# A change to a kernel

A Trainium2 kernel in Tile for eight cores. Each change is traced through the code before it is run; then its result is given, and at the end why.

## The inputs

From the reference program:

~~~python
kernel_name = 'mk_sandwich_d1_jaxref_r4_c7c149'
~~~

The reference program's inputs, by name, type and shape, before any split over the cores:

~~~text
L0_attn_x: bfloat16 [2, 4096, 256]
L0_attn_rms_w: bfloat16 [256]
L0_attn_W_in: bfloat16 [256, 1024]
L0_attn_conv_w: bfloat16 [512, 1, 4]
L0_attn_conv_b: bfloat16 [512]
L0_attn_W_x: bfloat16 [512, 544]
L0_attn_W_dt: bfloat16 [512, 512]
L0_attn_A_log: bfloat16 [512, 16]
L0_attn_W_out: bfloat16 [512, 256]
L0_ffn_router_w1: bfloat16 [256, 128]
L0_ffn_router_w2: bfloat16 [128, 16]
L0_ffn_w1: bfloat16 [16, 256, 512]
L0_ffn_w2: bfloat16 [16, 256, 512]
L0_ffn_w3: bfloat16 [16, 512, 256]
~~~

## The kernel

This version passes the check below. Parts that the changes do not touch are left out, as marked.

~~~python
import numpy as np
import concourse.bass as bass
from concourse import mybir
from concourse.kernels.custom_comms.mesh import tile_mesh_allgather_device, tile_mesh_alltoall_device
BF = mybir.dt.bfloat16
F = mybir.dt.float32
U32 = mybir.dt.uint32
AL = mybir.AluOpType
ACT = mybir.ActivationFunctionType
# ... lines 10 to 20 stand in the diff
def _tables():
    p = np.arange(128)
    e, R, s = p // 64, (p // 8) % 8, p % 8
    b = R // 4
    L = p // 32
    same = (L[:, None] == L[None, :])
    tri = same & (p[:, None] < p[None, :])
    spread = np.zeros((128, 128))
    spread[0:4, :] = (np.arange(4)[:, None] == L[None, :])
    k = np.array([[i for i in range(NP) if OF[i] <= 128 * s_ < OF[i] + NS[i]][0] for s_ in range(8)])[s]
    of, n = np.array(OF)[k], np.array(NS)[k]
    cst = np.zeros((128, 8), np.float32)
    cst[:, 0] = 8 * of + R * n + (128 * s - of)
    cst[:, 1] = b * 4096 + 4 * of + (R % 4) * n + (128 * s - of)
    cst[:, 2] = L * 64
    cst[:, 3] = L * 64 + 64
    mats = np.concatenate([np.eye(128), same, tri, spread], 1).astype(np.float32)
    r = np.arange(8)
    pc = np.zeros((8, 40), np.float32)
    pc[:, 0] = (r % 4 != 0)
    for c in range(8):
        for R_ in range(8):
            for e_ in range(2):
                for mine in range(2):
                    pc[c, 8 + (R_ * 2 + e_) * 2 + mine] = (R_, e_) < (c, mine)
    return cst, mats, pc
def kernel(tc, ins, outs):
    nc = tc.nc
    V, S, P, T = nc.vector, nc.scalar, nc.gpsimd, nc.tensor
    I = {k.replace("L0_attn_", "").replace("L0_ffn_", ""): v for k, v in ins.items()}
    out = outs[0]
    cst_np, mats_np, pc_np = _tables()
    cst_d = nc.inline_tensor(cst_np, name="cst_tab")
    mats_d = nc.inline_tensor(mats_np, name="mats_tab")
    pc_d = nc.inline_tensor(pc_np, name="pc_tab")
    pid = nc.sync.partition_id()
    bq = nc.s_assert_within(pid >> 2, 0, 1)
    base1 = nc.sync.snap(pid * 128 + bq * 3584)
    hoff = nc.s_assert_within(nc.sync.snap(pid * 128 + bq * 3584 - ((pid + 7) >> 3) * 3), 0, 8000)
    xf = I["x"][:, :, :].rearrange("b t d -> (b t) d")
    with tc.sbuf_pool(name="c", bufs=1) as C, tc.tile_pool(name="ps", bufs=1, space=bass.MemoryType.PSUM) as PS, \
         tc.tile_pool(name="dr", bufs=1, space=bass.MemoryType.DRAM) as D, \
         tc.sbuf_pool(name="sm", bufs=1) as SM:
# ... lines 64 to 86 stand in the diff
        rmsw = C.tile([128, 2], BF, name="rmsw")
        nc.sync.dma_start(rmsw[:], I["rms_w"][:].rearrange("(k p) -> p k", p=128))
        pc = C.tile([128, 40], F, name="pc")
        nc.sync.dma_start(pc[:], pc_d[bass.ds(pid, 1), :].to_broadcast([128, 40]))
        nc.sync.dma_start(cw[:], I["conv_w"][:, :, :].rearrange("(j p) o k -> p j (o k)", p=128))
        base2 = nc.sync.snap(pid * 256 + bq * 3072)
        def piece_base(k):
            return (base1 if NS[k] == 128 else base2) + 4 * OF[k]
        def load_x(k):
            o, n = OF[k] // 128, NS[k]
            nc.sync.dma_start(xa[:, o:o + n // 128], xf[bass.ds(piece_base(k), n), :].rearrange("(h p) d -> p h d", p=128))
        cb = C.tile([128, 4], BF, name="cb")
        nc.sync.dma_start(cb[:], I["conv_b"][:].rearrange("(j p) -> p j", p=128))
        load_x(1)
        for k in range(1, NP):
            nc.sync.dma_start(xh[3 * k - 3:3 * k, 1], xf[bass.ds(piece_base(k) - 3, 3), :])
        nc.sync.dma_start(wbc[:], I["W_x"][:, 512:544].rearrange("(j p) m -> p j m", p=128))
        ala = C.tile([64, 16], BF, name="ala")
        for j in range(4):
            o = nc.sync.snap(pid * 16 + j * 128)
            nc.sync.dma_start(ala[16 * j:16 * j + 16, :], I["A_log"][:, :][bass.ds(o, 16), :])
        for k in range(2, NP):
            load_x(k)
        wout = C.tile([128, 4, 256], BF, name="wout")
        rw1 = C.tile([128, 2, 128], BF, name="rw1")
        rw2 = C.tile([128, 16], BF, name="rw2")
        cst = C.tile([128, 8], F, name="cst")
        def late_loads():
            nc.sync.dma_start(wout[:], I["W_out"][:, :].rearrange("(j p) m -> p j m", p=128))
            nc.sync.dma_start(rw1[:], I["router_w1"][:, :].rearrange("(k p) m -> p k m", p=128))
            nc.sync.dma_start(rw2[:], I["router_w2"][:, :])
            nc.sync.dma_start(cst[:], cst_d[:, :])
        negh = C.tile([128, 16], F, name="negh")
        V.memset(negh[:], -0.5)
        mv = C.tile([128, 10, 2], F, name="mv")
        V.memset(mv[:], 1.0)
        rr = C.tile([128, 10], F, name="rr")
        ss = C.tile([128, 10], F, name="ss")
        nm = C.tile([128, 10], F, name="nm")
        sel = C.tile([128, 2, 8, 128], BF, name="sel")
        sel1 = C.tile([64, 8, 8], F, name="sel1")
        nA = C.tile([128, 8], F, name="nA")
        ysel = C.tile([128, 8, 2, 128], BF, name="ysel")
        nmask = C.tile([128, 16], F, name="nmask")
        V.memset(sel[:], 0.0)
        V.memset(ysel[:], 0.0)
        P.memset(sel1[:], 1.0)
        P.affine_select(sel1[:], sel1[:], pattern=[[-8, 8], [-1, 8]], compare_op=AL.is_equal, fill=0.0, base=0, channel_multiplier=1)
        P.memset(nmask[:], 1.0)
        P.affine_select(nmask[:], nmask[:], pattern=[[-8, 16]], compare_op=AL.is_ge, fill=0.0, base=0, channel_multiplier=1)
        P.affine_select(nmask[:], nmask[:], pattern=[[8, 16]], compare_op=AL.is_ge, fill=0.0, base=7, channel_multiplier=-1)
        V.tensor_copy(sel[0:64, 0].rearrange("c j (n d) -> c j n d", d=8), sel1[:].unsqueeze(2).to_broadcast([64, 8, 16, 8]))
        identb = C.tile([128, 128], BF, name="identb")
        V.tensor_copy(identb[:], ident)
        V.tensor_copy(sel[64:128, 1], sel[0:64, 0])
        def bn(dst, src, n):
            st = SM.tile([128, 6], F, name="st", tag="st", bufs=6)
            V.bn_stats(st[:n], src)
            V.bn_aggr(dst, st[:n])
        def col(i):
            return i + 1 if i else 0
        va = SM.tile([128, 10], F, name="va")
        def scales(c0, n):
            v_, m_ = va[:, c0:c0 + n], mv[:, c0:c0 + n, 1]
            r_, s_ = rr[:, c0:c0 + n], ss[:, c0:c0 + n]
            V.tensor_scalar(v_, m_, EPS, None, AL.add)
            P.tensor_tensor(r_, v_, negh[:, 0:n], AL.pow)
            yield
            V.tensor_tensor(v_, r_, r_, AL.mult)
            V.tensor_tensor(v_, v_, m_, AL.mult)
            V.tensor_scalar(v_, v_, EPS, None, AL.add)
            P.tensor_tensor(v_, v_, negh[:, 0:n], AL.pow)
            yield
            V.tensor_tensor(s_, v_, r_, AL.mult)
            V.scalar_tensor_tensor(nm[:, c0:c0 + n], mv[:, c0:c0 + n, 0], -1.0, s_, AL.mult, AL.mult)
        cwf = C.tile([128, 4, 4], F, name="cwf")
        rmsf = C.tile([128, 2], F, name="rmsf")
        rmsm = C.tile([128, 2], F, name="rmsm")
        cbf = C.tile([128, 4], F, name="cbf")
        diag = C.tile([128, 4, 4, 128], BF, name="diag")
# ... lines 167 to 181 stand in the diff
        bn(mv[:, 0, :], xa[:, 0, :], 128)
        bn(mv[0:3, 1, :], xh[0:3, 0], 3)
        g = scales(0, 2)
        next(g)
        V.tensor_copy(rmsf[:], rmsw[:])
        V.tensor_scalar(rmsm[:], rmsf[:], pc[:, 0:1], None, AL.mult)
        next(g)
        V.tensor_copy(cwf[:], cw[:])
# ... lines 190 to 209 stand in the diff
            for j in range(8):
                T.matmul(pa[:, j, :], sel[0:64, 0, j, :], ala[:], start=True, stop=True)
            am = C.tile([128, 8, 16], F, name="am")
            V.tensor_tensor(am[:], pa[:], nmask[:].unsqueeze(1).to_broadcast([128, 8, 16]), AL.mult)
            V.tensor_reduce(nA[:], am[:], AX.X, AL.add)
            pt = PS.tile([128, 8, 64], BF, name="pt", tag="mb", bufs=1)
            for j in range(8):
                T.transpose(pt[:, j, :], sel[0:64, 0, j, :], identb[0:64, 0:64])
            V.tensor_copy(ysel[:, :, 0, 0:64], pt[:])
            V.tensor_copy(ysel[:, :, 1, 64:128], pt[:])
        hlast = C.tile([128, 8, 2], BF, name="hlast")
        lg = C.tile([16, 1024], F, name="lg")
        xalld = D.tile([8192, 256], BF, name="xalld")
        outf = out[:, :, :].rearrange("b t d -> (b t) d")
        st_ = {}
        def front(k):
            n, i0 = NS[k], OF[k] // 128
            nt = n // 128
            first = k == 0
            xn = W.tile([128, nt, 256], F, name="xn", tag="xn", bufs=2)
            for h in range(nt):
                c = col(i0 + h)
                if first:
# ... lines 233 to 260 stand in the diff
                m = 0
                for xx in (xhi, xlo):
                    for kt in range(2):
                        T.matmul(dst, win[:, kt, j * 128:j * 128 + 128], xx[:, kt, lo:hi], start=(m == 0), stop=(m == 3))
                        m += 1
            def pre(j):
                pm = mm("pm")
                w_in(pm[:, 0:n + 3], j, 0, n + 3)
                return pm
            def hi_(j, pm):
                S.copy(ph_[:, j, 0:n + 3], pm[:, 0:n + 3])
            def lo_(j, pm):
                V.tensor_tensor(pl_[:, j, 0:n + 3], pm[:, 0:n + 3], ph_[:, j, 0:n + 3], AL.subtract)
            def conv(jj):
                pm = mm("cv")
                for j2 in range(2):
                    j = jj * 2 + j2
                    m = 0
                    for xx in (ph_, pl_):
                        for t in range(4):
                            T.matmul(pm[:, j2 * n:j2 * n + n], diag[:, j, t, :], xx[:, j, t:t + n], start=(m == 0), stop=(m == 7))
                            m += 1
                return pm
            def silu(jj, pm):
                for j2 in range(2):
                    j = jj * 2 + j2
                    S.activation(xs[:, j, :], pm[:, j2 * n:j2 * n + n], ACT.Silu, bias=cbf[:, j:j + 1])
            def split(jj):
                j = slice(2 * jj, 2 * jj + 2)
                (V if first else P).tensor_tensor(xsl[:, j, :], xs[:, j, :], xsh[:, j, :], AL.subtract)
            def xshc(jj):
                j = slice(2 * jj, 2 * jj + 2)
                (V.tensor_copy if first else S.copy)(xsh[:, j, :], xs[:, j, :])
            def res(jj):
                pm = mm("rs")
# ... lines 296 to 303 stand in the diff
                    j = jj * 2 + j2
                    m = 0
                    for xx in (xsh, xsl):
                        for kt in range(4):
                            T.matmul(pm[:, j2 * n:j2 * n + n], wc[:, kt, j * 128:j * 128 + 128], xx[:, kt, :], start=(m == 0), stop=(m == 7))
                            m += 1
                return pm
            def dta(jj, pm):
# ... lines 312 to 354 stand in the diff
                for kt in range(4):
# ... lines 356 to 384 stand in the diff
            n = NS[k]
            bd, bcd = st_[k]
            bb = W.tile([128, 8 * n], BF, name="bb", tag="bb", bufs=2)
            cc = W.tile([128, 8 * n], BF, name="cc", tag="cc", bufs=2)
            dts = W.tile([128, 4 * n], BF, name="dts", tag="dts", bufs=2)
            for b in range(2):
                nc.sync.dma_start(dts[64 * b:64 * b + 64, :], bd[0, :, 4 * b:4 * b + 4].rearrange("c r t -> c (r t)"))
            nc.sync.dma_start(bb[:], bcd[0:16].rearrange("n r t -> n (r t)").unsqueeze(1).to_broadcast([16, 8, 8 * n]))
            kk[k] = (bb, cc, dts)
        def load_cc(k):
            n = NS[k]
            nc.sync.dma_start(kk[k][1][:], st_[k][1][16:32].rearrange("n r t -> n (r t)").unsqueeze(1).to_broadcast([16, 8, 8 * n]))
        def load_dx(s):
            k, j = s
# ... lines 399 to 405 stand in the diff
                load_cc(k)
# ... lines 407 to 421 stand in the diff
        def scan(s, b):
# ... lines 423 to 429 stand in the diff
            k, j = s
            if k < NP - 1:
# ... lines 432 to 438 stand in the diff
            L = 4 * NS[k]
            if j == 0:
                st_["yp", k] = [PS.tile([128, 512], F, name=f"yp{b}", tag=f"yp{b}", bufs=1) for b in range(2)]
            yp = st_["yp", k]
            nq = L // 512
            for b in range(2):
                for q in range(nq):
                    T.matmul(yp[b][:], ysel[:, j, q, :], hcs[s][:, b * L + q * 512:b * L + q * 512 + 512],
                             start=(j == 0 and q == 0), stop=(j == 7 and q == nq - 1))
        def ycopy(k):
            n = NS[k]
            y64 = W.tile([64, 8, n], F, name="y64", tag="y64", bufs=1)
            w = 512 // n
            for b in range(2):
                for q in range(4 * n // 512):
                    r = 4 * b + w * q
                    S.copy(y64[:, r:r + w, :], st_["yp", k][b][64 * q:64 * q + 64, :].rearrange("p (a t) -> p a t", a=w))
            st_["y64", k] = y64
        def ysend(k):
            n = NS[k]
            yr = W.tile([128, 4, n], F, name="yr", tag="yr", bufs=1)
            tile_mesh_alltoall_device(tc, yr[:], st_["y64", k][:], "R (j a) S t -> S (R a) j t", sizes={"j": 4}, replica_groups=G8, stream="b")
            st_["y", k] = yr
        def ln_rstd(src, tag):
            m2 = SM.tile([128, 2], F, name="m2", tag="m2" + tag, bufs=4)
            bn(m2[:], src, 128)
            r2 = SM.tile([128, 1], F, name="r2", tag="r2" + tag, bufs=4)
            V.tensor_scalar(r2[:], m2[:, 1:2], EPS, None, AL.add)
            P.tensor_tensor(r2[:], r2[:], negh[:, 0:1], AL.pow)
            return m2, r2
        copies = []
        def back(k):
# ... lines 471 to 485 stand in the diff
            nb = SM.tile([128, 2], F, name="nbb", tag="nbb", bufs=2)
# ... lines 487 to 493 stand in the diff
                V.tensor_scalar(r2[:, 0:nt], m2[:, 0:nt, 1], EPS, None, AL.add)
                P.tensor_tensor(r2[:, 0:nt], r2[:, 0:nt], negh[:, 0:nt], AL.pow)
            def norm(dst, src, m2, r2, nb):
                if last:
                    for h in range(nt):
                        V.tensor_scalar(dst[:, h, :], src[:, h, :], m2[:, h, 0:1], r2[:, h:h + 1], AL.subtract, AL.mult)
                    return
                V.scalar_tensor_tensor(nb[:, 0:nt], m2[:, 0:nt, 0], -1.0, r2[:, 0:nt], AL.mult, AL.mult)
# ... lines 502 to 563 stand in the diff
                    return None
            return g
        def drain(g):
            while g is not None:
                g = step(g)
# ... lines 569 to 575 stand in the diff
            for _ in scales(2, 8):
                yield
            yield
            for _ in halo(1):
                yield
        h0 = halo(0)
        f0 = front(0)
        f0 = step(f0)
        h0 = step(h0)
        mkwc(0)
        f0 = step(f0)
        h0 = step(h0)
        V.tensor_copy(cbf[:], cb[:])
        h0 = step(h0)
        f0 = step(f0)
        f0 = step(f0)
        mkdiag(1)
        f0 = step(f0)
        mkwc(1)
        f0 = step(f0)
        mkdiag(2)
        f0 = step(f0)
        mkdiag(3)
        f0 = step(f0)
        mkwc(2)
# ... lines 601 to 650 stand in the diff
            if prev is not None:
                mul_c(prev)
                if prev[1] in HC_POOL:
                    delayed.append(prev)
# ... lines 655 to 680 stand in the diff
        W = wpool.__enter__()
        w1 = W.tile([128, 2, 2, 512], BF, name="w1")
        w2 = W.tile([128, 2, 2, 512], BF, name="w2")
        w3 = W.tile([128, 2, 4, 256], BF, name="w3")
        lgd = D.tile([8, 2, 1024], F, name="lgd")
        tile_mesh_alltoall_device(tc, lgd[:], lg[:], "R (S e) t -> S R e t", replica_groups=G8, stream="a")
        lt = W.tile([128, 128], F, name="lt")
        for e in range(2):
            (nc.sync if e else S).dma_start(lt[64 * e:64 * e + 64, :], lgd[:, e, :].rearrange("r (s f) -> r s f", s=8))
        for e in range(2):
            nc.sync.dma_start(w1[:, e], I["w1"][e].rearrange("(k p) f -> p k f", p=128))
            nc.sync.dma_start(w2[:, e], I["w2"][e].rearrange("(k p) f -> p k f", p=128))
            nc.sync.dma_start(w3[:, e], I["w3"][e].rearrange("(k p) f -> p k f", p=128))
        dat = W.tile([128, 136], F, name="dat")
        idx = W.tile([128, 64], U32, name="idx")
        io = W.tile([128, 256], F, name="io")
        P.iota(io[:], pattern=[[1, 256]], base=0, channel_multiplier=0, allow_small_or_imprecise_dtypes=True)
        iop = W.tile([128, 2], F, name="iop")
        P.iota(iop[:], pattern=[[128, 2]], base=0, channel_multiplier=1, allow_small_or_imprecise_dtypes=True)
        V.tensor_copy(dat[:, 129:131], cst[:, 0:2])
        cand = W.tile([4, 512], F, name="cand")
        lws = [lt]
        for i in range(8):
            V.max(dat[:, 8 * i:8 * i + 8], lws[i][:])
            if i == 0:
                nc.sync.dma_start(cand[:, 0:256], dat[:, 0:8])
            if i < 7:
                lw = W.tile([128, 128], F, name=f"lw{i}")
                V.match_replace(lw[:], dat[:, 8 * i:8 * i + 8], lws[i][:], -3.0e38)
                lws.append(lw)
        pv = mm("pv")
        T.transpose(pv[0:64, 0:128], dat[:, 0:64], ident)
        m8 = W.tile([64, 4, 8], F, name="m8")
        for l in range(4):
            V.max(m8[:, l, :], pv[0:64, 32 * l:32 * l + 32])
        for l in range(4):
            (S if l % 2 else nc.sync).dma_start(cand[l:l + 1, 256:320], m8[8:16, l, :])
            (S if l % 2 else nc.sync).dma_start(cand[l:l + 1, 320:512], m8[16:64, l, 0:4])
        for i in range(8):
            V.max_index(idx[:, 8 * i:8 * i + 8], dat[:, 8 * i:8 * i + 8], lws[i][:])
        V.tensor_copy(dat[:, 64:128], idx[:])
        t64 = W.tile([4, 64], F, name="t64")
        for i in range(8):
            V.max(t64[:, 8 * i:8 * i + 8], cand[:])
            if i < 7:
                V.match_replace(cand[:], t64[:, 8 * i:8 * i + 8], cand[:], -3.0e38)
        ps_ = mm("ps_")
        T.matmul(ps_[:, 0:64], spread[0:4, :], t64[:], start=True, stop=True)
        thr = W.tile([128, 1], F, name="thr")
        V.tensor_copy(thr[:], ps_[:, 63:64])
        V.tensor_scalar(dat[:, 131:132], ps_[:, 0:1], -1.0, None, AL.mult)
# ... lines 732 to 739 left out
        pc_ = mm("pc_")
        T.matmul(pc_[:, 0:1], tri, cnt[:], start=True, stop=True)
# ... lines 742 to 745 left out
        p1 = W.tile([128, 256], F, name="p1")
        t1 = W.tile([128, 256], F, name="t1")
        V.tensor_scalar(t1[:], io[:], dat[:, 128:129], None, AL.is_ge)
        V.scalar_tensor_tensor(p1[:], io[:], en[:], t1[:], AL.is_lt, AL.mult)
        pz = mm("pz")
        T.matmul(pz[:, 0:1], same, zp[:], start=True, stop=True)
        rd = W.tile([128, 1], F, name="rd")
        V.scalar_tensor_tensor(rd[:], pz[:, 0:1], 1e-9, se[:], AL.mult, AL.add)
# ... lines 754 to 759 left out
        for e in range(2):
            pg = mm("pg")
            T.matmul(pg[:, 0:133], p1[:, e * 128:e * 128 + 128], dat[:, 0:133], start=True, stop=True)
# ... lines 763 to 765 left out
            V.scalar_tensor_tensor(j1[:], io[:, 0:64], rs[:, 0:1], pg[:, 64:128], AL.is_equal, AL.mult, accum_out=rs[:, 2:3])
            V.tensor_scalar(idg[:, e:e + 1], pg[:, 129:130], rs[:, 2:3], None, AL.add)
            P.indirect_dma_start(out=xg[:, e, :], out_offset=None, in_=xalld[:],
# ... lines 769 to 771 left out
            V.scalar_tensor_tensor(j1[:], io[:, 0:64], rs[:, 0:1], pg[:, 0:64], AL.is_equal, AL.mult, accum_out=rs[:, 1:2])
# ... lines 773 to 775 left out
            V.tensor_tensor(wgt[:, e:e + 1], rs[:, 3:4], zz[:, 1:2], AL.mult)
# ... lines 777 to 779 left out
        for e in range(2):
            xl = W.tile([128, 256], F, name="xl", tag="xl", bufs=2)
            m2, r2 = ln_rstd(xg[:, e, :], "c")
            V.tensor_scalar(xl[:], xg[:, e, :], m2[:, 0:1], r2[:], AL.subtract, AL.mult)
            pt = mm("pt2")
            for kt in range(2):
                T.transpose(pt[:, kt * 128:kt * 128 + 128], xl[:, kt * 128:kt * 128 + 128], ident)
            xT = W.tile([128, 2, 128], BF, name="xT", tag="xT", bufs=2)
            V.tensor_copy(xT[:], pt[:, 0:256].rearrange("p (k t) -> p k t", k=2))
            g1 = mm("g1")
            g2 = mm("g2")
            for f in range(4):
                for kt in range(2):
                    T.matmul(g1[:, f * 128:f * 128 + 128], w1[:, e, kt, f * 128:f * 128 + 128], xT[:, kt, :], start=(kt == 0), stop=(kt == 1))
            for f in range(4):
                for kt in range(2):
                    T.matmul(g2[:, f * 128:f * 128 + 128], w2[:, e, kt, f * 128:f * 128 + 128], xT[:, kt, :], start=(kt == 0), stop=(kt == 1))
            ga = W.tile([128, 512], F, name="ga", tag="ga", bufs=2)
            S.activation(ga[:], g1[:], ACT.Silu)
            gv = W.tile([128, 4, 128], BF, name="gv", tag="gv", bufs=2)
            V.tensor_tensor(gv[:].rearrange("p f t -> p (f t)"), ga[:], g2[:], AL.mult)
            pe = mm("pe")
            for f in range(4):
                T.matmul(pe[:, 0:256], gv[:, f, :], w3[:, e, f, :], start=(f == 0), stop=(f == 3))
            V.tensor_scalar(rows[:, e, :], pe[:, 0:256], wgt[:, e:e + 1], None, AL.mult)
# ... lines 805 to 808 left out
        pi = mm("pi")
        for e in range(2):
            T.matmul(pi[:, e * 128:e * 128 + 128], idb[:, e, :], ident, start=True, stop=True)
# ... lines 812 to 819 left out
        dup = mm("dup")
        for e in range(2):
            n = 0
            for R in range(8):
                for e2 in range(2):
                    c = (R * 2 + e2) * 2 + e
                    T.matmul(dup[:, e:e + 1], mt[:, R, e2, e * 128:e * 128 + 128], pcb[:, c:c + 1], start=(n == 0), stop=(n == 15))
                    n += 1
        V.scalar_tensor_tensor(ido[:], dup[:, 0:2], 65536.0, ido[:], AL.mult, AL.add)
# ... lines 829 to 832 left out
        its = []
        for R in range(8):
            for e in range(2):
                it = W.tile([128, 1], U32, name=f"it{R}{e}")
                V.tensor_copy(it[:], ido8[:, R, e:e + 1])
                its.append(it)
        fin = [W.tile([128, 256], BF, name=f"fin{e}") for e in range(2)]
        scat = []
        for e in range(2):
            pf = mm("pf")
            n = 0
            for R in range(8):
                for e2 in range(2):
                    T.matmul(pf[:, 0:256], mt[:, R, e2, e * 128:e * 128 + 128], rows8[:, R, e2, :], start=(n == 0), stop=(n == 15))
                    n += 1
            cf = W.tile([128, 256], F, name="cf", tag="cf", bufs=2)
            S.copy(cf[:], pf[:, 0:256])
            m2, r2 = ln_rstd(cf[:], "d")
            V.tensor_scalar(cf[:], cf[:], m2[:, 0:1], r2[:], AL.subtract, AL.mult)
# ... lines 852 to 854 left out
            for R in range(8):
                sc = P.indirect_dma_start(out=outf, out_offset=bass.IndirectOffsetOnAxis(ap=its[R * 2 + e][:], axis=0), in_=fin8[:, R, :], in_offset=None,
# ... lines 857 to 861 left out
                scat.append(sc)
        wpool.__exit__(None, None, None)
~~~

## The check

Each version is built for the chip and then run in the instruction-level simulator with its race detector on. The run must end, and the outputs must be finite and agree with the reference within bounds. A version can fail by a data race, a semaphore race, a deadlock, NaN or inf, wrong values, a read of memory that it has not written, or a refusal by the build. The simulator fills memory that was never written with NaN and refuses most reads of bytes that still belong to an earlier tile. Tile gives a tile its slot at its first write; tiles of one tag take their slots in the order in which the code first writes them, while other ready work may be reordered; a deadlock over slots is found when the kernel is built.

## Change 1, to the kernel above

~~~diff
--- before.py
+++ after.py
@@ -10,11 +10,12 @@
 AX = mybir.AxisListType
 ET = mybir.EngineType
 G8 = [list(range(8))]
-NS = [128, 256, 256, 256, 128]
-OF = [0, 128, 384, 640, 896]
+NS = [128, 128, 256, 256, 128, 128]
+OF = [0, 128, 256, 512, 768, 896]
 NP = len(NS)
 EPS = 1e-5
 HC_POOL = (2, 5)
+LAG = 2.6
 def input_shard_spec():
     ax = ("core_a", "core_b", "hbm")
     return {"L0_ffn_w1": (ax, None, None), "L0_ffn_w2": (ax, None, None), "L0_ffn_w3": (ax, None, None)}
@@ -64,23 +65,23 @@
         wpool = tc.sbuf_pool(name="w", bufs=1)
         W = wpool.__enter__()
         def mm(name="mm"):
-            return PS.tile([128, 512], F, name=name, tag="mm", bufs=2)
+            return PS.tile([128, 512], F, name=name, tag="mm", bufs=3)
         def mb(name="mb"):
             return PS.tile([128, 512], F, name=name, tag="mb", bufs=1)
         order = tc.manual_schedule(engines={ET.PE, ET.Activation, ET.DVE, ET.Pool, ET.SP})
         order.__enter__()
         xa = C.tile([128, 8, 256], BF, name="xa")
-        xh = C.tile([12, 2, 256], BF, name="xh")
+        xh = C.tile([15, 2, 256], BF, name="xh")
         nc.sync.dma_start(xa[:, 0], xf[bass.ds(base1, 128), :])
         nc.sync.dma_start(xh[0:3, 0], xf[bass.ds(hoff, 3), :])
         mats = C.tile([128, 4, 128], F, name="mats")
         S.dma_start(mats[:], mats_d[:, :].rearrange("p (a m) -> p a m", a=4))
         ident, same, tri, spread = (mats[:, i, :] for i in range(4))
-        wxf = W.tile([128, 4, 512], BF, name="wxf", tag="u", bufs=3)
+        wxf = W.tile([128, 4, 512], BF, name="wxf", tag="dx", bufs=5)
         S.dma_start(wxf[:], I["W_x"][:, 0:512].rearrange("(j p) m -> p j m", p=128))
         win = C.tile([128, 2, 1024], BF, name="win")
         S.dma_start(win[:], I["W_in"][:, :].rearrange("(k p) m -> p k m", p=128))
-        wdt = W.tile([128, 4, 512], BF, name="wdt", tag="u", bufs=3)
+        wdt = W.tile([128, 4, 512], BF, name="wdt", tag="dx", bufs=5)
         S.dma_start(wdt[:], I["W_dt"][:, :].rearrange("(j p) m -> p j m", p=128))
         wbc = C.tile([128, 4, 32], BF, name="wbc")
         cw = C.tile([128, 4, 4], BF, name="cw")
@@ -167,15 +168,15 @@
         def mkdiag(j):
             for t in range(4):
                 V.tensor_scalar(diag[:, j, t, :], identb[:], cwf[:, j, t:t + 1], None, AL.mult)
-        wxt = W.tile([128, 4, 512], BF, name="wxt", tag="u", bufs=3)
+        wxt = W.tile([128, 4, 512], BF, name="wxt", tag="dx", bufs=5)
         for kt in range(4):
-            pt = PS.tile([128, 512], BF, name="ptx", tag="dp", bufs=3)
+            pt = PS.tile([128, 512], BF, name="ptx", tag="dp", bufs=2)
             for j in range(4):
                 T.transpose(pt[:, j * 128:j * 128 + 128], wxf[:, j, kt * 128:kt * 128 + 128], identb[:])
             S.copy(wxt[:, kt, :], pt[:])
         wc = C.tile([128, 4, 512], BF, name="wc")
         def mkwc(j):
-            pt = PS.tile([128, 512], F, name="pwc", tag="dp", bufs=3)
+            pt = PS.tile([128, 512], F, name="pwc", tag="dp", bufs=2)
             for kt in range(4):
                 T.matmul(pt[:], wxt[:, kt, j * 128:j * 128 + 128], wdt[:, kt, :], start=(kt == 0), stop=(kt == 3))
             S.copy(wc[:, j, :], pt[:])
@@ -190,20 +191,20 @@
         mkdiag(0)
         for _ in g:
             pass
-        hal = C.tile([128, 2, 15], F, name="hal")
+        hal = C.tile([128, 2, 18], F, name="hal")
         def halo(w):
-            n, p0 = (3, 0) if w == 0 else (12, 3)
+            n, p0 = (3, 0) if w == 0 else (15, 3)
             c = 1 if w == 0 else 9
-            xnh = C.tile([12, 256], F, name=f"xnh{w}")
+            xnh = C.tile([15, 256], F, name=f"xnh{w}")
             V.tensor_scalar(xnh[:n], xh[0:n, w], mv[0:n, c, 0:1], ss[0:n, c:c + 1], AL.subtract, AL.mult)
             yield
             ph = mb("ph")
             for kt in range(2):
-                T.transpose(ph[:, kt * 12:kt * 12 + n], xnh[:n, kt * 128:kt * 128 + 128], ident[0:n, 0:n])
+                T.transpose(ph[:, kt * 16:kt * 16 + n], xnh[:n, kt * 128:kt * 128 + 128], ident[0:n, 0:n])
             yield
             rm = rmsm if w == 0 else rmsf
             for kt in range(2):
-                V.tensor_scalar(hal[:, kt, p0:p0 + n], ph[:, kt * 12:kt * 12 + n], rm[:, kt:kt + 1], None, AL.mult)
+                V.tensor_scalar(hal[:, kt, p0:p0 + n], ph[:, kt * 16:kt * 16 + n], rm[:, kt:kt + 1], None, AL.mult)
             yield
         def late_consts():
             pa = PS.tile([128, 8, 16], F, name="pa", tag="mb", bufs=1)
@@ -233,28 +234,28 @@
                     V.tensor_scalar(xn[:, h, :], xa[:, i0 + h, :], mv[:, c, 0:1], ss[:, c:c + 1], AL.subtract, AL.mult)
                 else:
                     S.activation(xn[:, h, :], xa[:, i0 + h, :], ACT.Identity, bias=nm[:, c:c + 1], scale=ss[:, c:c + 1])
-            yield
+            yield LAG
             xnT = mm("xnT")[:, 0:2 * n].rearrange("p (k t) -> p k t", k=2)
             for h in range(nt):
                 for kt in range(2):
                     T.transpose(xnT[:, kt, h * 128:h * 128 + 128], xn[:, h, kt * 128:kt * 128 + 128], ident)
-            yield
+            yield LAG
             xhi = W.tile([128, 2, n + 4], BF, name="xhi", tag="xhi", bufs=2)
             xlo = W.tile([128, 2, n + 4], BF, name="xlo", tag="xlo", bufs=2)
             for kt in range(2):
                 S.activation(xhi[:, kt, 3:n + 3], xnT[:, kt, :], ACT.Copy, scale=rmsf[:, kt:kt + 1])
             V.tensor_copy(xhi[:, :, 0:3], hal[:, :, 3 * k:3 * k + 3])
             V.tensor_tensor(xlo[:, :, 0:3], hal[:, :, 3 * k:3 * k + 3], xhi[:, :, 0:3], AL.subtract)
-            yield
+            yield LAG
             for kt in range(2):
                 V.scalar_tensor_tensor(xlo[:, kt, 3:n + 3], xnT[:, kt, :], rmsf[:, kt:kt + 1], xhi[:, kt, 3:n + 3], AL.mult, AL.subtract)
-            yield
+            yield LAG
             ph_ = W.tile([128, 4, n + 4], BF, name="xph", tag="xph", bufs=1)
             pl_ = W.tile([128, 4, n + 4], BF, name="xpl", tag="xpl", bufs=1)
             xs = W.tile([128, 4, n], F, name="xs", tag="xs", bufs=1)
             xsh = W.tile([128, 4, n], BF, name="xsh", tag="xsh", bufs=1)
             xsl = W.tile([128, 4, n], BF, name="xsl", tag="xsl", bufs=1)
-            sres = W.tile([128, 4, n], F, name="sres", tag="sres", bufs=3)
+            sres = W.tile([128, 4, n], F, name="sres", tag="sres", bufs=4)
             st_["sres", k] = sres
             both = W.tile([128, 2, 4, n], BF, name="both", tag="both", bufs=2)
             def w_in(dst, j, lo, hi):
@@ -296,8 +297,8 @@
                 for j2 in range(2):
                     w_in(pm[:, j2 * n:j2 * n + n], 4 + jj * 2 + j2, 3, n + 3)
                 return pm
-            def res_act(jj, pm):
-                S.activation(sres[:, jj * 2:jj * 2 + 2, :], pm[:, 0:2 * n].rearrange("p (a t) -> p a t", a=2), ACT.Silu)
+            def res_cp(jj, pm):
+                S.copy(sres[:, jj * 2:jj * 2 + 2, :], pm[:, 0:2 * n].rearrange("p (a t) -> p a t", a=2))
             def dtm(jj):
                 pm = mm("dt")
                 for j2 in range(2):
@@ -312,43 +313,38 @@
                 S.activation(both[:, 0, jj * 2:jj * 2 + 2, :], pm[:, 0:2 * n].rearrange("p (a t) -> p a t", a=2), ACT.Softplus)
             def dtx(jj):
                 V.tensor_tensor(both[:, 1, jj * 2:jj * 2 + 2, :], both[:, 0, jj * 2:jj * 2 + 2, :], xsh[:, jj * 2:jj * 2 + 2, :], AL.mult)
-            p0 = pre(0)
-            p1 = pre(1)
-            yield
-            hi_(0, p0)
-            hi_(1, p1)
-            yield
-            lo_(0, p0)
-            p2 = pre(2)
-            lo_(1, p1)
-            yield
+            pp = [pre(j) for j in range(3)]
+            yield LAG
+            for j in range(3):
+                hi_(j, pp[j])
+            yield LAG
+            for j in range(3):
+                lo_(j, pp[j])
+            yield LAG
+            p3 = pre(3)
+            r0 = None if first else res(0)
             c0 = conv(0)
-            hi_(2, p2)
-            yield
-            lo_(2, p2)
+            yield LAG
+            hi_(3, p3)
+            if not first:
+                res_cp(0, r0)
+            yield LAG
+            lo_(3, p3)
+            yield LAG
+            c1 = conv(1)
+            r1 = None if first else res(1)
+            yield LAG
             silu(0, c0)
-            p3 = pre(3)
-            yield
-            hi_(3, p3)
-            xshc(0)
-            yield
-            lo_(3, p3)
-            split(0)
-            yield
-            c1 = conv(1)
-            r0 = None if first else res(0)
-            yield
             silu(1, c1)
             if not first:
-                res_act(0, r0)
-                r1 = res(1)
-            yield
+                res_cp(1, r1)
+                S.activation(sres[:], sres[:], ACT.Silu)
+            xshc(0)
             xshc(1)
-            if not first:
-                res_act(1, r1)
-            yield
+            yield LAG
+            split(0)
             split(1)
-            yield
+            yield LAG
             pm = mm("bcp")
             m = 0
             for xx in (xsh, xsl):
@@ -356,29 +352,28 @@
                     T.matmul(pm[0:32, 0:n], wbc[:, kt, :], xx[:, kt, :], start=(m == 0), stop=(m == 7))
                     m += 1
             d0 = dtm(0)
-            yield
+            d1 = dtm(1)
+            yield LAG
             bc = W.tile([32, n], BF, name="bc", tag="bc", bufs=2)
             S.copy(bc[:], pm[0:32, 0:n])
             dta(0, d0)
-            d1 = dtm(1)
-            yield
+            dta(1, d1)
             bcd = D.tile([32, 8, n], BF, name=f"bcd{k}")
             tile_mesh_allgather_device(tc, bcd[:], bc[:], "R n t -> S n R t", replica_groups=G8, stream="a")
-            dta(1, d1)
+            yield LAG
             dtx(0)
-            yield
             dtx(1)
-            yield
+            yield LAG
             bd = D.tile([2, 64, 8, n], BF, name=f"bd{k}")
             tile_mesh_alltoall_device(tc, bd[:], both[:], "R (S a) q j t -> S q (j a) R t", replica_groups=G8, stream="a")
             st_[k] = (bd, bcd)
-            yield
+            yield LAG
             if first:
-                for jj in range(2):
-                    r0 = res(jj)
-                    yield
-                    res_act(jj, r0)
-                    yield
+                r0, r1 = res(0), res(1)
+                yield LAG
+                for jj, r in enumerate((r0, r1)):
+                    S.activation(sres[:, jj * 2:jj * 2 + 2, :], r[:, 0:2 * n].rearrange("p (a t) -> p a t", a=2), ACT.Silu)
+                yield LAG
         SL = [(k, j) for k in range(NP) for j in range(8)]
         dxs, us, aa, hhs, hcs, kk = {}, {}, {}, {}, {}, {}
         def loads(k):
@@ -399,7 +394,7 @@
             n = NS[k]
             if j == 0:
                 loads(k)
-            dx = W.tile([128, 8 * n], BF, name="dx", tag="dx", bufs=3)
+            dx = W.tile([128, 8 * n], BF, name="dx", tag="dx", bufs=5)
             nc.sync.dma_start(dx[:], st_[k][0][1, 8 * j:8 * j + 8].rearrange("d r t -> d (r t)").unsqueeze(0).to_broadcast([16, 8, 8 * n]))
             dxs[s] = dx
             if j == 0:
@@ -407,15 +402,15 @@
         def mul_u(s):
             k, j = s
             n = NS[k]
-            u = W.tile([128, 8 * n], BF, name="u", tag="u", bufs=3)
-            (V if s == (0, 0) else P).tensor_tensor(u[:], dxs[s][:], kk[k][0][:], AL.mult)
+            u = dxs[s]
+            (V if s == (0, 0) else P).tensor_tensor(u[:], u[:], kk[k][0][:], AL.mult)
             us[s] = u
         def decay(s, b):
             k, j = s
             L = 4 * NS[k]
-            a = W.tile([128, L], F, name="a", tag="a", bufs=4)
+            a = W.tile([128, L], F, name="a", tag="a", bufs=6)
             for q in range(L // 512):
-                dp = PS.tile([128, 512], F, name="dp", tag="dp", bufs=3)
+                dp = PS.tile([128, 512], F, name="dp", tag="dp", bufs=2)
                 T.matmul(dp[:], sel[:, b, j, :], kk[k][2][:, q * 512:q * 512 + 512], start=True, stop=True)
                 S.activation(a[:, q * 512:q * 512 + 512], dp[:], ACT.Exp, scale=nA[:, j:j + 1])
             aa[s, b] = a
@@ -423,7 +418,7 @@
             k, j = s
             L = 4 * NS[k]
             if b == 0:
-                hhs[s] = W.tile([128, 2 * L], BF, name="hh", tag="hh", bufs=3)
+                hhs[s] = W.tile([128, 2 * L], BF, name="hh", tag="hh", bufs=4)
             V.tensor_tensor_scan(hhs[s][:, b * L:b * L + L], aa[s, b][:], us[s][:, b * L:b * L + L],
                                  0.0 if k == 0 else hlast[:, j, b:b + 1], AL.mult, AL.add)
         def keep(s):
@@ -432,7 +427,7 @@
                 V.tensor_copy(hlast[:, j, :], hhs[s][:].rearrange("p (b t) -> p b t", b=2)[:, :, 4 * NS[k] - 1])
         def mul_c(s):
             k, j = s
-            hcs[s] = W.tile([128, 8 * NS[k]], BF, name="hc", tag="hc", bufs=3)
+            hcs[s] = hhs[s]
             (P if j in HC_POOL else V).tensor_tensor(hcs[s][:], hhs[s][:], kk[k][1][:], AL.mult)
         def outp(s):
             k, j = s
@@ -471,15 +466,21 @@
             n, i0 = NS[k], OF[k] // 128
             nt = n // 128
             last = k == NP - 1
+            ycopy(k)
+            yield LAG
+            ysend(k)
+            yield 7.0
             yr = st_["y", k]
-            yg = W.tile([128, 4, n], BF, name="yg", tag="yg", bufs=1)
+            yg = W.tile([128, 4, n], BF, name="yg", tag="yg", bufs=2)
             (V if last else P).tensor_tensor(yg[:], yr[:], st_["sres", k][:], AL.mult)
-            yield
+            yield LAG
+            while k and ("done", k - 1) not in st_:
+                yield 0.5
             po = mb("po")
             for h in range(nt):
                 for kt in range(4):
                     T.matmul(po[:, h * 256:h * 256 + 256], yg[:, kt, h * 128:h * 128 + 128], wout[:, kt, :], start=(kt == 0), stop=(kt == 3))
-            yield
+            yield LAG
             o = W.tile([128, nt, 256], F, name="o", tag="o", bufs=1)
             m2 = SM.tile([128, 2, 2], F, name="m2b", tag="m2b", bufs=2)
             r2 = SM.tile([128, 2], F, name="r2b", tag="r2b", bufs=2)
@@ -487,7 +488,7 @@
             for h in range(nt):
                 c = col(i0 + h)
                 V.scalar_tensor_tensor(o[:, h, :], xa[:, i0 + h, :], rr[:, c:c + 1], po[:, h * 256:h * 256 + 256], AL.mult, AL.add)
-            yield
+            yield LAG
             def stats(src, m2, r2):
                 for h in range(nt):
                     bn(m2[:, h, :], src[:, h, :], 128)
@@ -502,62 +503,62 @@
                 for h in range(nt):
                     S.activation(dst[:, h, :], src[:, h, :], ACT.Identity, bias=nb[:, h:h + 1], scale=r2[:, h:h + 1])
             stats(o, m2, r2)
-            yield
-            yield
+            yield 2 * LAG
             x1 = W.tile([128, nt, 256], F, name="x1", tag="x1", bufs=1)
             norm(x1, o, m2, r2, nb)
-            yield
+            yield LAG
             V.tensor_tensor(x1[:], x1[:], xa[:, i0:i0 + nt, :], AL.add)
-            yield
+            yield LAG
             xb = W.tile([128, nt, 256], BF, name="xb", tag="xb", bufs=2)
             S.copy(xb[:], x1[:])
             m3 = SM.tile([128, 2, 2], F, name="m3b", tag="m3b", bufs=2)
             r3 = SM.tile([128, 2], F, name="r3b", tag="r3b", bufs=2)
             nb3 = SM.tile([128, 2], F, name="nb3", tag="nb3", bufs=2)
             stats(x1, m3, r3)
-            yield
+            yield 2 * LAG
             xr = xalld[8 * OF[k]:8 * OF[k] + 8 * n, :].rearrange("(r t) d -> r t d", r=8)
             tile_mesh_allgather_device(tc, xr, xb[:], "R p h d -> S R (h p) d", replica_groups=G8, stream="c")
-            yield
+            yield LAG
             x2 = W.tile([128, nt, 256], F, name="x2", tag="o", bufs=1)
             norm(x2, x1, m3, r3, nb3)
-            yield
+            yield LAG
             x1T = mb("x1T")[:, 0:2 * n].rearrange("p (k t) -> p k t", k=2)
             for h in range(nt):
                 for kt in range(2):
                     T.transpose(x1T[:, kt, h * 128:h * 128 + 128], x2[:, h, kt * 128:kt * 128 + 128], ident)
-            yield
+            yield LAG
             x1h = W.tile([128, 2, n], BF, name="x1h", tag="x1h", bufs=1)
             x1l = W.tile([128, 2, n], BF, name="x1l", tag="x1l", bufs=1)
             S.copy(x1h[:], x1T)
-            yield
+            yield LAG
             V.tensor_tensor(x1l[:], x1T, x1h[:], AL.subtract)
-            yield
+            yield LAG
             pm = mb("pr")
             m = 0
             for xx in (x1h, x1l):
                 for kt in range(2):
                     T.matmul(pm[:, 0:n], rw1[:, kt, :], xx[:, kt, :], start=(m == 0), stop=(m == 3))
                     m += 1
-            yield
+            yield LAG
             hd = W.tile([128, n], F, name="hd", tag="hd", bufs=1)
             S.activation(hd[:], pm[:, 0:n], ACT.Silu)
             hdh = W.tile([128, n], BF, name="hdh", tag="hdh", bufs=1)
             hdl = W.tile([128, n], BF, name="hdl", tag="hdl", bufs=1)
             S.copy(hdh[:], hd[:])
-            yield
+            yield LAG
             V.tensor_tensor(hdl[:], hd[:], hdh[:], AL.subtract)
-            yield
+            yield LAG
             pm = mb("pl")
             T.matmul(pm[0:16, 0:n], rw2[:], hdh[:], start=True, stop=False)
             T.matmul(pm[0:16, 0:n], rw2[:], hdl[:], start=False, stop=True)
-            yield
+            yield LAG
             S.copy(lg[:, OF[k]:OF[k] + n], pm[0:16, 0:n])
             for b in range(2):
                 r0 = 8 * OF[k] + 4 * b * n
                 cp = nc.sync.dma_start(out[b, 4 * OF[k]:4 * OF[k] + 4 * n, :], xalld[r0:r0 + 4 * n, :])
                 copies.append(cp)
-            yield
+            st_["done", k] = True
+            yield LAG
         def step(g, m=1):
             for _ in range(m):
                 if g is not None and next(g, "end") == "end":
@@ -569,7 +570,7 @@
         def stats_rest():
             for i in (1, 2):
                 bn(mv[:, col(i), :], xa[:, i, :], 128)
-            bn(mv[0:12, 9, :], xh[:, 1], 12)
+            bn(mv[0:15, 9, :], xh[:, 1], 15)
             yield
             for i in range(3, 8):
                 bn(mv[:, col(i), :], xa[:, i, :], 128)
@@ -601,50 +602,67 @@
         f0 = step(f0)
         f0 = step(f0)
         f0 = step(f0)
-        f0 = step(f0)
         mkwc(3)
         sr = stats_rest()
         while 0 not in st_:
             f0 = step(f0)
             if f0 is not None:
                 sr = step(sr)
+        drain(sr)
         late_consts()
         S.activation(nA[:], nA[:], ACT.Exp)
         V.tensor_scalar(nA[:], nA[:], -1.0, None, AL.mult)
-        drain(sr)
+        drain(f0)
+        def fronts():
+            for k in range(1, NP):
+                while clock[1] < k - 2:
+                    yield 0.5
+                yield from front(k)
+        clock = [0.0, -1]
+        jobs = []
+        def run(d):
+            clock[0] += d
+            for q in list(jobs):
+                while q[1] <= clock[0]:
+                    lag = next(q[0], None)
+                    if lag is None:
+                        jobs.remove(q)
+                        break
+                    q[1] = max(clock[0], q[1]) + lag if lag != 0.5 else clock[0] + 0.5
+        fq = [fronts(), 0.0]
+        jobs.append(fq)
+        run(0.0)
+        for _ in range(3):
+            run(LAG)
         load_dx(SL[0])
         load_dx(SL[1])
+        for _ in range(4):
+            run(LAG)
         load_dx(SL[2])
-        drain(f0)
-        fr, bk = front(1), None
-        fr = step(fr, 8)
+        load_dx(SL[3])
         mul_u(SL[0])
         mul_u(SL[1])
-        decay(SL[0], 0)
-        decay(SL[0], 1)
+        for s in SL[0:2]:
+            decay(s, 0)
+            decay(s, 1)
         late_loads()
         prev, delayed = None, []
         for g, s in enumerate(SL):
             k, j = s
-            nxt = SL[g + 1] if g + 1 < len(SL) else None
-            def chores(nf, nb):
-                nonlocal fr, bk
-                fr = step(fr, nf)
-                bk = step(bk, nb)
-            if j == 2 and k > 0:
-                bk = back(k - 1)
-            if g + 3 < len(SL):
-                if SL[g + 3][1] == 0:
-                    drain(fr)
-                    fr = None
-                load_dx(SL[g + 3])
-            if g + 2 < len(SL):
-                mul_u(SL[g + 2])
+            clock[1] = k
+            nx2 = SL[g + 2] if g + 2 < len(SL) else None
+            d = 1.5 * NS[k] / 256
+            if g + 4 < len(SL):
+                while SL[g + 4][0] not in st_:
+                    run(0.5)
+                load_dx(SL[g + 4])
+            if nx2:
+                mul_u(nx2)
             scan(s, 0)
-            if nxt:
-                decay(nxt, 0)
-            chores(1, 1)
-            ready = [t for t in delayed]
+            if nx2:
+                decay(nx2, 0)
+            run(d)
+            ready = list(delayed)
             delayed = []
             for t in ready:
                 outp(t)
@@ -655,26 +673,20 @@
                 else:
                     outp(prev)
                 if prev[1] == 7:
-                    ycopy(prev[0])
-            chores(1, 1)
+                    jobs.append([back(prev[0]), clock[0]])
+            run(d)
             scan(s, 1)
-            if nxt:
-                decay(nxt, 1)
-            chores(1, 1)
+            if nx2:
+                decay(nx2, 1)
+            run(d)
             keep(s)
-            chores(1, 1)
-            if j == 0 and k > 0:
-                ysend(k - 1)
+            run(d)
             prev = s
-            if j == 7:
-                drain(bk)
-                bk = None
-                fr = front(k + 2) if k + 2 < NP else None
         mul_c(prev)
         outp(prev)
-        ycopy(NP - 1)
-        ysend(NP - 1)
-        drain(back(NP - 1))
+        jobs.append([back(NP - 1), clock[0]])
+        while jobs:
+            run(0.5)
         order.__exit__(None, None, None)
         wpool.__exit__(None, None, None)
         wpool = tc.sbuf_pool(name="w2", bufs=1, reuse_waits="tile")
~~~

### Trace

1. Hunks in order.
   - Tables: NS and OF go to six pieces, and LAG appears.
   - Tags: `mm` bufs 2→3, `xh` 12→15 rows, wxf/wdt/wxt move from tag `u` to `dx` (bufs 5).
   - `dp` goes 3→2, `hal` 15→18 columns, and the halo transpose stride 12→16.
   - `front`: yields carry LAG, `sres` bufs 3→4, `res_cp` plus an in-place Silu, and a new order of PSUM tiles.
   - `load_dx` has bufs 5. `mul_u` works in place on dx, `a` has bufs 6, `hh` bufs 4, and `mul_c` works in place on hh.
   - `back`: takes in ycopy/ysend, yg bufs 2, a "done" gate, timed yields.
   - Driver: `fronts`, `run`, `jobs`; loads at g+4, mul_u and decay at g+2.

2. Pieces. OF + NS gives 128, 256, 512, 768, 896, 1024, so the pieces tile 0..1024 without gaps. `piece_base` for n=128 is pid*128 + bq*3584 + 4*OF, which equals bq*4096 + 4*OF + (pid%4)*128. For n=256, bq*3072 gives the matching form. The highest row is 4480+3584+128 = 8192, inside xf. `_tables` derives its piece from OF and NS, so `cst[:, 0]` follows.

3. Halo. `for k in range(1, NP)` writes `xh[3k-3:3k, 1]`, rows 0..14 for k=1..5. Statistics are taken over `xh[0:15, 1]` into column 9, which `scales(2, 8)` covers. `halo(1)` writes hal columns 3..17, and front(5) reads 15..17, inside 18. The transposes write ph columns 0..14 and 16..30 and the reads use the same offsets. Each is its own start with no accumulation. No stale column is read.

4. PSUM banks: mm 3 + mb 1 + dp 2 + yp0 + yp1 = 8. The old sum was 2+1+3+2 = 8. It fits exactly.

5. mm slots, the first place where a cycle could arise. For k>0, xnT is fully read before `pp = [pre(j) for j in range(3)]` takes three. All three are read by hi_ and lo_ before p3, r0, c0 are written. Then p3 ends at `lo_(3, p3)` and r0 at `res_cp(0, r0)`, both before `c1 = conv(1)` and r1. c0 stays, giving c0, c1, r1 = three. Both silu calls and `res_cp(1, r1)` precede pm, d0, d1. For k=0, p3, c0, c1, then bcp, d0, d1, then r0, r1 after bcp and d0 are read. No allocation waits on a later line. `fronts` runs one front at a time, and nothing else in the loop uses mm.

6. Start of front(0). Hand count of steps: xn, xnT, (hal by the third h0 step), xhi at step 3, xlo 4, pp 5, hi 6, lo 7, conv(0) at 8. diag 0 and 1 are made before step 8. Steps 9, 10, 11 are hi_(3), lo_(3), conv(1), after mkdiag(3). mkwc(3) comes before dtm, which first appears at step 14. One `f0 = step(f0)` was dropped, and the order still supplies wc before its reader. `drain(sr)` stands before late_consts, so halo(1)'s mb tile is read out before `pa` takes the bank.

7. dx slots. Does `load_dx(SL[g + 4])` ever need a slot whose last reader is emitted later? At g=0, dx 0..3 are live and dx4 is the fifth. The three weights were last read by mkwc(3). At g=1, dx5 needs dx0, whose last reader `scan(s, 1)` was emitted at g=0. At g=20, dx24 takes dx19's slot, scanned at g=19. At the end g+4 stops at 47. Five suffice exactly. Bytes: 8*256*2 = 4096 and 4*512*2 = 4096.

8. In-place u. `u = dxs[s]`, multiplied by bb with out and in0 the same access pattern, bf16 in SBUF, legal for GpSimd. Nothing else reads raw dx. It runs at g+2, before that slot's scan. Tile orders DMA, Pool and DVE by access history.

9. In-place hc. `keep` needs the unmultiplied state. keep(s) is emitted in iteration g, and `mul_c(prev)` for the same s in g+1, so the write follows the read. The scan of the next piece reads hlast, not hh. Live hh at scan(g,0): g, g-1 and perhaps a delayed g-2; three of four. VectorE's overlap hazard concerns partial overlap, and here the ranges coincide.

10. a, dp, kk. Before the loop a holds 4. At iteration g, a(g,0) is scanned before decay(nx2, 0), so four stay live of six. bb/cc/dts(k+1) load at j=4 of piece k. Their older tiles belong to k-1, whose last reader mul_c((k-1,7)) was emitted at (k,0). Two slots hold. decay at g+2 follows loads at g+4.

11. yp. `jobs.append([back(prev[0]), clock[0]])` falls at j=0 of the next piece, immediately before `run(d)`, which makes q[1] <= clock and emits ycopy. yp of the new piece is first written by outp at j=1. So the bank is read before it is reused. Delayed outp(2) and outp(5) still fall between j=0 (start) and j=7 (stop).

12. Overlapping backs. Apart from the `run(0.5)` waits for `st_`, a 128 piece takes 8*4*0.75 = 24 units, a 256 piece 48. A back takes 19 LAG + 7, about 56. y64 and yr have one slot: back(k) emits ysend at 2.6 and yg at about 9.6, and back(k+1) starts no earlier than 24, apart from the few units by which the tail start differs. So yr(k) is read first. yg with two: back(3) is held by done(2) only briefly, so po(3) comes in piece 4. yg(4) comes at about 10 in piece 5, and yg(5) about 10 after the loop, when yg(3) is gone. mb, o, x1 and the rest follow the gate `("done", k - 1) not in st_`, so they are sequential.

13. sres. front(4) starts at piece 2 and writes sres(4) after back(0)'s yg at about 10 units into piece 1. front(5) starts at piece 3, after yg(1) at about 10 into piece 2. Four slots suffice. The in-place `S.activation(sres[:], sres[:], ACT.Silu)` follows both copies.

14. Python loops. `while SL[g + 4][0] not in st_` needs front(k) at clock[1] = k-1, while the gate asks only k-2, so it ends. Every printed yield of front and back gives a number, so `next(q[0], None)` drops no live job.

15. Space. Per partition: u -12, hc -12, dx +8, hh +4, a +8, sres +4, yg +2 gives about +2 KiB. The visible tiles add to about 190 KiB, below the roughly 208 KiB that the Trainium skill's SBUF page leaves usable.

16. Cross-core order. Every core emits the same sequence of collectives on streams a, b and c, and each consumer is emitted after its collective. The internals of the mesh helpers are not printed.

17. Weighing. No fault was found. The riskiest new access is the in-place mul_c over state that keep must read, closed by `keep(s)` standing before the next iteration's `mul_c(prev)`. Next is the exact five-slot dx budget, closed by scan(g-1,1). The remaining doubt is unseen helper behaviour and slot cycles under the manual order. The forecast is a pass.

Verdict before the run: it passes the check (chance of passing: 80 in 100).

### Result

The version passed the check.

## Why change 1 passed

A near version deadlocked:

~~~text
concourse.bass_interp.DeadlockException: Deadlock detected!
Tile pa_510 (needed by I-511, InstMatmult from kernel.py::212) is waiting for a slot of tag 'mb' of pool 'ps' (bufs=1); all of that tag's slots are held by ph_507.
Tile dx_683 (needed by I-684, InstDMACopy from kernel.py::398) is waiting for a slot of tag 'dx' (without tag= or offset=, a tile's tag is its name) of pool 'w' (bufs=5); all of that tag's slots are held by dx_576, dx_579, dx_640, dx_642, dx_666.
If the tiles on a line above must be live at the same time, raise bufs= for their tag or give some of them another tag.
[cut]
~~~

From that version to this one:

~~~diff
--- before.py
+++ after.py
@@ -472,7 +472,9 @@
             yield 7.0
             yr = st_["y", k]
-            yg = W.tile([128, 4, n], BF, name="yg", tag="yg", bufs=1)
+            yg = W.tile([128, 4, n], BF, name="yg", tag="yg", bufs=2)
             (V if last else P).tensor_tensor(yg[:], yr[:], st_["sres", k][:], AL.mult)
             yield LAG
+            while k and ("done", k - 1) not in st_:
+                yield 0.5
             po = mb("po")
             for h in range(nt):
@@ -556,4 +558,5 @@
                 cp = nc.sync.dma_start(out[b, 4 * OF[k]:4 * OF[k] + 4 * n, :], xalld[r0:r0 + 4 * n, :])
                 copies.append(cp)
+            st_["done", k] = True
             yield LAG
         def step(g, m=1):
@@ -606,8 +609,8 @@
             if f0 is not None:
                 sr = step(sr)
+        drain(sr)
         late_consts()
         S.activation(nA[:], nA[:], ACT.Exp)
         V.tensor_scalar(nA[:], nA[:], -1.0, None, AL.mult)
-        drain(sr)
         drain(f0)
         def fronts():
~~~

The place most easily broken is the single `mb` bank between `halo(1)` and `late_consts()`. `stats_rest` writes `ph` in its sixth step and reads it out in its seventh. The shorter `front(0)` leaves too few steps: 11 of its steps run before the `while 0 not in st_` loop, and `st_[0]` is set in the 17th. The loop therefore gives `sr` exactly 6 steps, and `ph` is written but not read. `drain(sr)` before `late_consts()` emits the missing reads first.

The near version had `drain(sr)` after the `V.tensor_scalar` on `nA`. Its message says `pa_510` waits for the `mb` slot held by `ph_507`. Under `manual_schedule`, DVE's product with `pa` stands ahead of DVE's read of `ph`, so neither can go. The deciding rule comes from the message and the code: with one slot, under a manual schedule that lists the engine, the old tile's last reader must not stand behind the new tile's reader on the same engine. The line on `dx_683` is likely a consequence, since `nA`, and so the scans, depend on `pa`.

The original kernel had the late drain too, but there 12 steps preceded the loop and `st_[0]` came at the 20th, so `sr` got 8 steps and `ph` was already read.

On a chip. No chip run of this version is shown, and a pass in the simulator leaves that open.

The trace in hindsight. The forecast was right. Step 6 decided it: "`drain(sr)` stands before late_consts, so halo(1)'s mb tile is read out before `pa` takes the bank" names the very order that the near version lacked. Step 6 did not count the 6 `sr` steps that make the move necessary, and step 17 ranked the in-place `mul_c` and the `dx` budget as riskier. One detail of step 7 is false: `mkwc` reads `wxt` and `wdt` but not `wxf`, whose last readers are the transposes into `ptx`, emitted before any `mkwc`; its slot is free earlier, so the count of five stands. Step 16 rested on mesh helpers that are not printed. The run settles, for the simulator, the open doubt of step 17 about slot cycles under the manual order and helper behaviour.

To carry over. When a generator stepped inside a counted loop loses steps under a manual schedule, recount how far its companion generator gets, and check that a one-slot PSUM tile is read out before code emitted next takes the slot.
